# A change to a kernel

A Trainium2 kernel in raw Bass. Each change is traced through the code before it is run; then its result is given, and at the end why.

## The inputs

From the reference program:

~~~python
kernel_name = 'mk_adaln_d1_jaxref_r4_69b49a'
~~~

The reference program's inputs, by name, type and shape:

~~~text
L0_attn_out: float32 [4, 2048, 256]
L0_attn_Ww: float32 [256, 256]
L0_attn_Wr: float32 [256, 256]
L0_attn_decay: float32 [4]
L0_attn_log_alpha: float32 [4]
L0_ffn_w1_w: float32 [1024, 256]
L0_ffn_w1_s: float32 [1024]
L0_ffn_w2_w: float32 [1024, 256]
L0_ffn_w2_s: float32 [1024]
L0_ffn_h1_w: float32 [1024, 1024]
L0_ffn_h1_s: float32 [1024]
L0_ffn_h2_w: float32 [1024, 1024]
L0_ffn_h2_s: float32 [1024]
L0_ffn_w3_w: float32 [256, 1024]
L0_ffn_w3_s: float32 [256]
L0_c: float32 [4, 256]
L0_wmod: float32 [256, 1536]
~~~

## The kernel

This version passes the check below. Parts that the changes do not touch are left out, as marked.

~~~python
from contextlib import ExitStack
import numpy as np
import concourse.bass as bass
from concourse import mybir
F32 = mybir.dt.float32
F32R = mybir.dt.float32r
I32 = mybir.dt.int32
U16 = mybir.dt.uint16
ACT = mybir.ActivationFunctionType
ALU = mybir.AluOpType
AX = mybir.AxisListType
P = 128
B, T, D = 4, 2048, 256
H, DH, C = 4, 64, 64
HID = 1024
KT = D // P
HK = HID // P
NB = B // 2
NP = NB * (H // 2)
STEPS = T // C
TOK = NB * P
HB = C // 2
SB = 8
FS = SB - 1
FS_ROWS = {1: (7, 6), 2: (5, 4), 3: (3, 2, 1)}
FS_PARTS = len(FS_ROWS)
MASKS = 3
PASS = 12
BETWEEN = 3
BASES = 3
SQ = 32
SQS = P // SQ
READS = 16 * SQS
EPS = 1e-5
# ... lines 35 to 38 left out
BLOCKS = BLK_W3 + HK * KT
SLOT = 8
SLOTS = BLOCKS // SLOT
UNIT_SLOTS = 2
CO_E, CO_DIST, CO_ID = 0, 1, 2
CO_FIRST = CO_ID + P
CO_EYE = CO_FIRST
CO_SUB = CO_EYE + SB
CO_MASK = CO_SUB + HB // SB
CO_BLK = CO_MASK + MASKS * C
CO_UP = CO_BLK + 2
CO_TURN = CO_UP + C
CO_ROW = CO_TURN + P
CO_UNIT = CO_ROW + P
CO_N = CO_UNIT + HB
CHECKS = {0: (0,), 1: (1,), 2: (2, 3, 4), 3: (5,), 4: (6,), 5: (7, 8, 9, 10)}
WARM_START, WARM_CHAIN, WARM_LINK, WARM_FLAG, WARM_JUMP = 3, 4, 1, 2, 1
ROUNDS_ACT = {2: (4, 5)} | {3 + k: (6 + k,) for k in range(11)}
ROUNDS_POOL = {0: (0, 2), 1: (1, 3)} | {5 + k: (17 + k,) for k in range(5)}
def constants():
# ... lines 59 to 74 left out
    return c
def half(k):
    return slice(C * k, C * k + C)
def adaln_block(nc, x, wts, wv, wr, wmod, cT, scales, s3, decay, const, out):
    with ExitStack() as ctx:
        def sb(name, shape, dt=F32, c=ctx):
            return c.enter_context(nc.sbuf_tensor(name, [P] + list(shape), dt))
        def sem(name):
            return ctx.enter_context(nc.semaphore(name))
        def sems(name, n):
            return [sem(f"{name}{i}") for i in range(n)]
        main(nc, ctx, sb, sem, sems, x, wts, wv, wr, wmod, cT, scales, s3, decay, const, out)
def main(nc, ctx, sb, sem, sems, x, wts, wv, wr, wmod, cT, scales, s3, decay, const, out):
    pow_dram = nc.dram_tensor("decay_powers", (H, P), F32, kind="Internal").ap()
    h_dram, r_dram, x_dram = (nc.dram_tensor(k, (SQS, NP, SQS, SQ, SQ), F32, kind="Internal").ap() for k in ("h_squares", "r_squares", "x_squares"))
    duo = [ctx.enter_context(nc.psum_tensor(f"duo{i}", [P, 2, 512], F32)) for i in range(2)]
    solo = [ctx.enter_context(nc.psum_tensor(f"solo{i}", [P, 512], F32)) for i in range(2)]
    mlp = [ctx.enter_context(nc.psum_tensor(f"mlp{i}", [P, 512], F32)) for i in range(2)]
    wv_sb = sb("wv_sb", [KT, D])
    wr_turned = sb("wr_turned", [KT, D])
    scale_sb = sb("scale_sb", [4, HK])
    cb1 = sb("cb1", [KT, B])
    sbm = sb("sbm", [KT, B])
    with ExitStack() as before:
        w_raw = sb("w_raw", [BLOCKS, P], F32, before)
    w_hi = sb("w_hi", [BLOCKS, P], F32R)
    con = sb("con", [CO_N])
    mods = sb("mods", [NB, 4, D])
    sa, ca1, ga, gbs = (mods[:, :, k, :] for k in range(4))
    level_mask = sb("level_mask", [MASKS, 2, H // 2, C])
    intra_mask = sb("intra_mask", [2, NB, H // 2, C])
    head_decay = sb("head_decay", [H // 2, 2, C])
    tail_decay = sb("tail_decay", [H])
    chunk_decay = sb("chunk_decay", [H // 2])
    minus_half = sb("minus_half", [NB * H])
    flag_i = sb("flag_i", [1], I32)
    state = sb("state", [NP, 2, DH])
    rT = [sb(f"rT{i}", [NP, 2, C + 1]) for i in range(2)]
    xin = sb("xin", [NB, D])
    last = sb("last", [NB, D])
    slot_low = sb("slot_low", [SLOTS // UNIT_SLOTS])
    NPAIR = H // 2
    DEC_PAIR, DEC_ALL, DEC_ALPHA = slice(0, NPAIR), slice(NPAIR, NPAIR + H), slice(NPAIR + H, NPAIR + H + NPAIR)
    with ExitStack() as early:
        wmod_sb = sb("wmod_sb", [KT, 6 * D], F32, early)
        cT_sb = sb("cT_sb", [KT, B], F32, early)
        scT = sb("scT", [KT, B], F32, early)
        scB = sb("scB", [KT, B, C], F32, early)
# ... lines 123 to 130 left out
        powers = sb("powers", [H], F32, early)
        pow_row_sb = sb("pow_row_sb", [P], F32, early)
        hank = sb("hank", [H, C], F32, early)
        low_bits = sb("low_bits", [UNIT_SLOTS * SLOT * P], F32, early)
    act_hi = [sb(f"act_hi{i}", [HK, TOK], F32R) for i in range(2)]
    act_lo = [sb(f"act_lo{i}", [HK, TOK], F32R) for i in range(2)]
    xh, xl = (sb(k, [KT, TOK], F32R) for k in ("xh", "xl"))
    any_low = sb("any_low", [1])
    row_low = sb("row_low", [1])
    x_in, x_next = sem("x_in"), sem("x_next")
    decay_in, first_in, const_in, c_in, small_in = sem("decay_in"), sem("first_in"), sem("const_in"), sem("c_in"), sem("small_in")
    wmod_in, hi_in = sems("wmod_in", 2), sems("hi_in", SLOTS // UNIT_SLOTS)
    exp_ready, gamma_ready, pow_ready = sem("exp_ready"), sem("gamma_ready"), sem("pow_ready")
    pow_turned, pow_row, pow_out, pow_in, pow_full = sem("pow_turned"), sem("pow_row"), sem("pow_out"), sem("pow_in"), sem("pow_full")
    gate_done, gates_wide = sem("gate_done"), sem("gates_wide")
    rounded, checked, flag_col, flag_row, flag_set = sems("rounded", 2), sem("checked"), sem("flag_col"), sem("flag_row"), sem("flag_set")
    spread_done, mod_full, gates_spread, col_full = (sem(k) for k in (
        "spread_done", "mod_full", "gates_spread", "col_full"))
    shift_ready, gates_ready, cols_ready, near_tables, tables_ready, heads_ready, wr_ready = (sem(k) for k in (
        "shift_ready", "gates_ready", "cols_ready", "near_tables", "tables_ready", "heads_ready", "wr_ready"))
    pool_done, cleared, warm_set = sem("pool_done"), sem("cleared"), sem("warm_set")
    ident = con[:, CO_ID:CO_ID + P]
    st1 = sb("st1", [NB, 6])
    mv1 = sb("mv1", [NB, 2])
    ve1 = sb("ve1", [NB])
    rstd1 = sb("rstd1", [NB])
    h = sb("h", [NB, D])
    r = sb("r", [NB, D])
    ss = sb("ss", [NB * H])
    ssm = sb("ssm", [NB * H])
    rinv = sb("rinv", [NB * H])
# ... lines 162 to 166 left out
    intra = [sb(f"intra{i}", [2, NP, C]) for i in range(2)]
# ... lines 168 to 171 left out
    STAY, BACK = slice(0, NP), slice(NP, 2 * NP)
# ... lines 173 to 186 left out
    vn = sb("vn", [NP, 2, DH])
    o_state = sb("o_state", [NP, P])
# ... lines 189 to 214 left out
    low_ready, rows_ready, term_ready, sub_ready = sem("low_ready"), sem("rows_ready"), sem("term_ready"), sem("sub_ready")
    inv_ready, inv_t_ready, inv_moved, diag_ready = sem("inv_ready"), sem("inv_t_ready"), sem("inv_moved"), sem("diag_ready")
    step_full, step_ready, square_turned, square_ready = (sem(k) for k in (
        "step_full", "step_ready", "square_turned", "square_ready"))
    first_full, first_ready, rest_full, wide_ready = sem("first_full"), sem("first_ready"), sem("rest_full"), sem("wide_ready")
    mi_full, mi_ready, own_full, own_ready = sem("mi_full"), sem("mi_ready"), sem("own_full"), sem("own_ready")
    pred_full, inter_full, u_ready, vn_full, vn_ready, ds_full, state_ready = (sem(k) for k in (
        "pred_full", "inter_full", "u_ready", "vn_full", "vn_ready", "ds_full", "state_ready"))
    state_decayed = sem("state_decayed")
    o_state_ready, oT_ready, ao_full, ao_scaled, x1_ready = sem("o_state_ready"), sem("oT_ready"), sem("ao_full"), sem("ao_scaled"), sem("x1_ready")
    ln2_stats, ln2_mv, ln2_ve, ln2_rstd, xn2_ready = (sem(k) for k in (
        "ln2_stats", "ln2_mv", "ln2_ve", "ln2_rstd", "xn2_ready"))
    h2T_full, h2_ready, xh_ready, xl_ready = sem("h2T_full"), sem("h2_ready"), sem("xh_ready"), sem("xl_ready")
    l_full, l_act, l_ready = sems("l_full", 3), sems("l_act", 3), sems("l_ready", 3)
# ... lines 229 to 236 left out
    def listed(first, columns, between):
        items = list(first)
        for item in columns:
            items += [item] + between.get(item[:2], [])
        return items
    mixed = listed([("norm2", 0, 0), ("turn", 0, 0)], late + layers[:2 * HK], {
# ... lines 243 to 251 left out
        ("l2", 0): [("old", 0, 0), ("norm", 0, 2), ("flip", 0, 2)],
        ("l2", 1): [("keys", 0, 0)],
        ("l2", 2): [("join", 0, 0), ("wide", 0, 1), ("square", 0, 2)],
        ("l2", 3): [("length", 0, 2)],
        ("l2", 4): [("n", 3, 1), ("unit", 0, 2), ("state", 0, 0), ("flip", 1, 2)],
        ("l2", 5): [("residual", 0, 2), ("rg", 0, 1)],
        ("l2", 6): [("attn_out", 0, 0)],
    })
    alone = [(*item, 0) if len(item) == 2 else item for item in (
        ("check", 0), ("ready", 0), ("start", 0), ("spread", 0), ("tables", 0), ("gram", 0), ("heads", 0), ("check", 1), ("values", 0), ("gates", 0), ("warm", WARM_CHAIN),
        ("intra", 0), ("fs", 0), ("fs", 1), ("fs", 2), ("fs", 3), ("expand", 0), ("far", 0), ("stats", 0, 1), ("check", 2), ("n", 1),
        ("warm", WARM_LINK), ("n", 2), ("warm", WARM_LINK), ("n", 3), ("heads", 1), ("warm", WARM_LINK), ("norm", 0, 1), ("round", 0), ("square", 0, 1), ("length", 0, 1),
        ("solve", 0), ("check", 3), ("unit", 0, 1), ("wr", 0), ("keys", 0), ("solve", 1), ("start", 0, 1), ("check", 4), ("round", 1), ("residual", 0), ("state", 0),
        ("gram", 1, 1), ("rg", 0, 1), ("intra", 0, 1), ("check", 5), ("fs", 0, 1), ("attn_out", 0), ("values", 0, 1), ("pred", 0, 1), ("warm_end", WARM_FLAG))]
    opening = [(*item, 0) for item in (
        ("norm2", 0), ("turn", 0), ("fs", 1), ("flag", 0), ("u", 0), ("flag", 1), ("ln2", 0), ("ln2", 1), ("parts", 0), ("residual", 0),
        ("round", 2), ("silu", 0))]
    second = listed([], layers[:2 * HK], {
        ("l1", 0): [("fs", 2, 0)],
        ("l1", 2): [("fs", 3, 0)],
        ("l1", 4): [("expand", 0, 0), ("far", 0, 0)],
        ("l1", 7): [("n", 1, 0), ("stats", 0, 1)],
        ("l2", 0): [("round", 3, 0), ("n", 2, 0), ("norm", 0, 1)],
        ("l2", 1): [("round", 4, 0), ("n", 3, 0), ("keys", 0, 0), ("square", 0, 1)],
        ("l2", 2): [("round", 5, 0)],
        ("l2", 3): [("round", 6, 0), ("solve", 0, 0), ("length", 0, 1)],
        ("l2", 4): [("round", 7, 0), ("old", 0, 0), ("solve", 1, 0), ("unit", 0, 1)],
        ("l2", 5): [("round", 8, 0), ("state", 0, 0)],
        ("l2", 6): [("round", 9, 0), ("attn_out", 0, 0), ("start", 0, 1), ("rg", 0, 1)],
        ("l2", 7): [("round", 10, 0), ("values", 0, 1), ("norm2", 0, 1), ("gram", 0, 1), ("intra", 0, 1), ("residual", 0, 1)],
    })
    third = listed([], late + layers[:2 * HK], {
        ("l3", 0): [("round", 11, 0), ("fs", 0, 0)],
        ("l3", 1): [("round", 12, 0), ("pred", 0, 0), ("turn", 0, 0), ("u", 0, 0), ("fs", 1, 0)],
# ... lines 286 to 290 left out
        ("l3", 7): [("parts", 0, 0), ("silu", 0, 0), ("length", 0, 1), ("n", 2, 0), ("y", 0, 0), ("unit", 0, 1), ("y", 1, 0), ("n", 3, 0)],
        ("l1", 0): [("start", 0, 1)],
        ("l1", 2): [("gram", 0, 1), ("intra", 0, 1)],
        ("l1", 7): [("solve", 0, 0), ("fs", 0, 1), ("fs", 1, 1)],
        ("l2", 0): [("old", 0, 0), ("values", 0, 1), ("keys", 0, 0), ("fs", 2, 1)],
        ("l2", 1): [("solve", 1, 0), ("fs", 3, 1), ("expand", 0, 1), ("stats", 0, 2)],
        ("l2", 2): [("state", 0, 0), ("norm", 0, 2), ("flip", 0, 2)],
        ("l2", 3): [("far", 0, 1), ("n", 1, 1), ("square", 0, 2)],
        ("l2", 4): [("length", 0, 2), ("attn_out", 0, 0)],
        ("l2", 5): [("n", 2, 1), ("unit", 0, 2), ("flip", 1, 2), ("residual", 0, 2), ("rg", 0, 1)],
        ("l2", 7): [("n", 3, 1)],
    })
    def low_halves(words):
        return words.bitcast(U16).rearrange("p (n two) -> p two n", two=2)[:, 0, :]
# ... lines 305 to 317 left out
    def of_step(name, k, n):
        return n - 1 if name == "l3" else n
    def begun(n, items):
        if items is mixed:
            return min(n + 2, STEPS) if isinstance(n, int) else n + 2
        return 3 if items is third else n + 1
    def first_step(step):
        step(0, 0, alone)
        step(1, 1, opening)
    def run(eng, step):
        step(1, 1, second)
        step(2, 2, third)
        passes = (STEPS - 5) // PASS
        with nc.Fori(0, passes, engines=(eng.engine,), hint_back_edge=True) as i:
            for j in range(PASS):
                step(PASS * i + 3 + j, (3 + j) % (2 * BASES), mixed)
        for n in range(3 + PASS * passes, STEPS + 2):
            step(n, n % (2 * BASES), mixed)
    def after(eng, semaphore, value):
        if not isinstance(value, int) or value > 0:
            eng.wait_ge(semaphore, value)
    def tokens(dram, c, t):
        rows = slice(t * C, (t + 1) * C) if isinstance(t, int) else bass.ds(t * C, C)
        return dram[c::2, rows, :].rearrange("b p d -> p b d")
    def by_square(blocks):
        return blocks.rearrange("p (c q n) -> p c q n", c=SQS, n=SQ)
    def second_one(a):
        return isinstance(a, int) and a == 1
    def x_of(a):
        return y if second_one(a) else xin
    def h_of(a):
        return x1[1] if second_one(a) else h
    def turned_h(a):
        return mlp[0][:] if second_one(a) else duo[0][:, 0, :]
    def turned_r(a):
        return mlp[1][:] if second_one(a) else duo[0][:, 1, :]
    def grams(a, e):
        bank = mlp[e] if second_one(a) else duo[1][:, e, :]
        return bank[:, 0:NP * (C + 1)].rearrange("p (q n) -> p q n", n=C + 1)
    gated = [mlp[0], mlp[1], solo[0]]
    def y_bank(k, items):
        return solo[1] if k == 1 and items is mixed else mlp[k]
    def nth(n, k):
        return HK * n - (HK - 1 - k)
    blocks = [(q, c, e) for q in range(NP) for c, e in ((0, 0), (1, 1), (0, 1), (1, 0))]
    quarters = [(e, q, c, i) for e in range(2) for q in range(NP) for c in range(2) for i in range(2)]
    def quarter(c, i):
        return slice(C * c + HB * i, C * c + HB * i + HB)
    def of_head(ap):
        return ap.rearrange("p (k n) -> p k n", n=HB)
    pair_of = [(b, hp) for b in range(NB) for hp in range(H // 2)]
    UNITS = 3 * HK + 2 * NB
    unit = {key[:2]: u for u, key in enumerate(layers)} | {("y", b): 3 * HK + 2 * b for b in range(NB)}
    def units_done(m, u):
        return UNITS * m - (UNITS - 1 - u)
    def store_last(eng, c):
        for b in range(NB):
            eng.wait_ge(y_last[b], 1)
            eng.dma_start(tokens(out, c, STEPS - 1)[:, b:b + 1, :], y[half(c), b:b + 1, :]).then_inc(y_out, 16)
    with nc.Block() as block:
        @block.sync
        def _(sp):
            def load(parts):
                for dst, blk, count in parts:
                    sp.dma_start(w_full[:, dst:dst + count, :],
                                 wts[blk // SLOT].rearrange("p (b n) -> p b n", n=P)[:, blk % SLOT:blk % SLOT + count, :]).then_inc(w_in, 32 // len(parts))
# ... lines 384 to 396 left out
            def load_late(m):
                for k in range(HK):
                    if k == 0:
                        sp.wait_ge(l_full[1], nth(m, HK - 1))
                    else:
                        sp.wait_ge(l_full[2], nth(m, k - 1))
                    load([(0, BLK_H2 + HK * k, HK)])
            def load_last(m):
                for k in range(NB):
                    if k == 0:
                        sp.wait_ge(l_full[2], nth(m, HK - 1))
                    else:
                        sp.wait_ge(y_full[k - 1], m)
                    load([(0, BLK_W3, SLOT)])
                    sp.wait_ge(y_half[k], m)
                    load([(0, BLK_W3 + SLOT, SLOT)])
            def program(general):
                run(sp, lambda *args: step(general, *args))
            def keys(p):
                kg_rows = kg[p][:].rearrange("p (b q) e d -> p b (q e d)", b=NB)
                for c in range(2):
                    sp.dma_start(kg_rows[C * c + 1:C * c + C], r[C * c:C * c + C - 1]).then_inc(keys_in, 16)
                    sp.dma_start(kg_rows[C * c:C * c + 1], last[C * c:C * c + 1]).then_inc(keys_in, 16)
            def last_token(n):
                sp.wait_ge(keys_in, 64 * (n + 1))
                for c in range(2):
                    sp.dma_start(last[C * c:C * c + 1], r[C * c + C - 1:C * c + C]).then_inc(last_in, 16)
            def move_inverse(a):
                sp.wait_ge(inv_t_ready, a + 1)
                for c in range(2):
                    sp.dma_start(first_inv_t[half(1 - c)], square_t[half(c)]).then_inc(inv_moved, 16)
            def turn_squares(blocks, dram, rows, done, out, into):
                sp.dma_start(dram.rearrange("c q i p n -> (i p) (c q) n"), blocks.rearrange("p (m n) -> p m n", n=SQ)).then_inc(out, 16)
                sp.wait_ge(out, 16 * done)
                for c in range(SQS):
                    sp.dma_start(rows[SQ * c:SQ * c + SQ].rearrange("p (m n) -> p m n", n=SQ), dram[c].rearrange("q i p n -> p (q i) n")).then_inc(into, 16)
            def move_normed(n):
                sp.wait_ge(xn2_turned, n - 2)
                turn_squares(x_blocks, x_dram, x_rows, n - 2, x_out, x_rows_in)
            def move_blocks(a):
                sp.wait_ge(v_full, a)
                sp.wait_ge(h_turned, a - 3)
                turn_squares(h_blocks, h_dram, hT[:].rearrange("p b k n -> p (b k n)"), a - 3, h_out, hT_in)
                sp.wait_ge(r_turned, a - 3)
                turn_squares(r_blocks, r_dram, r_rows, a - 3, r_out, rT_in)
            def load_tokens(t):
                for c in range(2):
                    sp.dma_start(xin[half(c)], tokens(x, c, t)).then_inc(x_in, 16)
            def attention(a, p):
                sp.wait_ge(base_ready, a + 1)
                if not isinstance(a, int) or a + 1 < STEPS:
                    load_tokens(a + 1)
                sp.wait_ge(r_ready, a + 1)
                keys(p)
                last_token(a)
            def step(general, n, g, items):
# ... lines 453 to 455 left out
                if whole or 2 <= n <= STEPS + 1:
# ... lines 457 to 467 left out
                    else:
                        sp.wait_ge(y_ready, n - 1)
                        for c in range(2):
                            sp.dma_start(tokens(out, c, n - 2), y[half(c)]).then_inc(y_out, 16)
                if general and (whole or n <= STEPS):
                    load_layers(n)
# ... lines 474 to 482 left out
            for i in range(SLOTS // UNIT_SLOTS):
# ... lines 484 to 489 left out
                if i == 1:
                    for c in range(2):
                        sp.dma_start(y[half(c)], tokens(x, c, 1)).then_inc(x_next, 16)
                if i == 4:
                    sp.wait_ge(cleared, 1)
# ... lines 495 to 511 left out
        def _(pool):
            def rsqrt(dst, src, done):
                pool.tensor_tensor(dst[:], src[:], minus_half[:, 0:src.shape[1]], ALU.pow).then_inc(done, 1)
            def stats(a):
                pool.wait_ge(ln1_ve, a + 1)
                rsqrt(rstd1, ve1, ln1_rstd)
            def length(a):
                pool.wait_ge(ss_floor, a + 1)
                rsqrt(rinv, ssm, rinv_ready)
            def masked(dst, mask, e):
                return pool.tensor_tensor(dst[:, e].rearrange("p (b q) n -> p b (q n)", b=NB),
                                          gram[:, e].rearrange("p (b q) n -> p b (q n)", b=NB),
                                          level_mask[:, mask, e].rearrange("p q n -> p (q n)").unsqueeze(1).to_broadcast([P, NB, P]), ALU.mult)
            def step(n, g, items):
                def part(name, k, a, phase):
# ... lines 527 to 578 left out
                    if (name == "lead" or name == "solve" and k == 0) and items is not alone:
                        pool.wait_ge(inter_full, a)
                        by_head = state[:].rearrange("p (b q) c d -> p b q (c d)", b=NB)
                        pool.tensor_tensor(by_head, by_head, chunk_decay[:].unsqueeze(1).unsqueeze(3).to_broadcast([P, NB, H // 2, 2 * DH]),
# ... lines 583 to 609 left out
        def _(act):
            def block_diagonal(a):
                act.wait_ge(rest_full, a + 1)
                after(act, own_full, a)
                after(act, mi_full, a)
                for i in range(2):
                    ins = act.activation(diag[:, :, HB * i:HB * (i + 1)], of_head(duo[1][:, 1, 0:2 * NP * HB]), ACT.Copy, scale=con[:, CO_BLK + i:CO_BLK + i + 1])
                    ins.then_inc(diag_ready if i else wide_ready, 1)
            def new_values(a):
                act.wait_ge(vn_full, a + 1)
                act.copy(vn[:].rearrange("p q e n -> p (q e n)"), solo[1][:]).then_inc(vn_ready, 1)
            def step(n, g, items):
                def part(name, k, a, phase):
# ... lines 623 to 675 left out
                    if name == "lead" or name == "solve" and k == 0:
                        act.wait_ge(own_full, now)
                        act.copy(vn[:].rearrange("p q e n -> p (q e n)"), solo[1][:]).then_inc(own_ready, 1)
                        act.wait_ge(mi_full, now)
                        act.activation(mi[:].rearrange("p k n -> p (k n)"), duo[0][:, 1, 2 * NP * HB:4 * NP * HB], ACT.Copy, scale=-1.0).then_inc(mi_ready, 1)
                    if name == "old":
                        act.wait_ge(inter_full, a)
                        act.copy(o_state[:].rearrange("p (b q) n -> p b (q n)", b=NB), duo[1][:, :, NP * DH:2 * NP * DH]).then_inc(o_state_ready, 1)
                    if name == "join" or name == "solve" and k == 1:
                        new_values(a)
# ... lines 686 to 700 left out
                    if name == "l1":
# ... lines 702 to 704 left out
                        act.activation(gate[k % 2][:], gated[k % 3][:, 0:TOK], ACT.Silu,
                                       scale=scale_sb[:, 0, k:k + 1]).then_inc(l_act[0], 1)
                        for j in ([k - 1] if k > 0 else []) + ([k] if k == HK - 1 else []):
                            act.wait_ge(prod_ready, nth(n, j))
# ... lines 709 to 735 left out
            for c in range(2):
                shifted = bass.AP(pow_dram.tensor, pow_dram.offset, [[1, C], [P, H], [1, C]])
                act.dma_start(hank[half(c)], shifted).then_inc(pow_in, 16)
            first_step(step)
            run(act, step)
            store_last(act, 1)
        @block.vector
        def _(dve):
            def norm_stats(src, st, mv, ve, count, stats_done, mv_done, ve_done):
                for b in range(NB):
                    ins = dve.bn_stats(st[:, b, :], src[:, b, :])
                ins.then_inc(stats_done, 1)
                dve.wait_ge(const_in, 16)
                dve.wait_ge(stats_done, count)
                for b in range(NB):
                    ins = dve.bn_aggr(mv[:, b, :], st[:, b, :])
                ins.then_inc(mv_done, 1)
                dve.wait_ge(mv_done, count)
                dve.tensor_scalar(ve[:], mv[:, :, 1], EPS, None, ALU.add).then_inc(ve_done, 1)
            def norm(name, nxt):
                a = nxt - 1
                if name == "stats":
# ... lines 758 to 782 left out
                if name == "unit":
                    dve.wait_ge(rinv_ready, nxt)
                    dve.tensor_tensor(r[:].rearrange("p b (h d) -> p (b h) d", h=H), h_of(a)[:].rearrange("p b (h d) -> p (b h) d", h=H),
                                      rinv[:].unsqueeze(2).to_broadcast([P, NB * H, DH]), ALU.mult).then_inc(r_ready, 1)
            def first_part(a):
                dve.wait_ge(first_full, a + 1)
                dve.transpose(square_t[:].rearrange("p k n -> p (k n)"), duo[1][:, 0, 0:2 * NP * HB]).then_inc(square_turned, 1)
                dve.tensor_tensor(first_two[:], first_inv_t, of_head(duo[1][:, 0, 2 * NP * HB:4 * NP * HB]), ALU.subtract).then_inc(first_ready, 1)
                dve.wait_ge(const_in, 16)
                dve.wait_ge(square_turned, a + 1)
                dve.tensor_tensor(square_t[:], square_t[:], con[:, CO_UNIT:CO_UNIT + HB].unsqueeze(1).to_broadcast([P, 2 * NP, HB]),
                                  ALU.add).then_inc(square_ready, 1)
            def first_part_moved(a):
                squares, terms = slice(0, NP * HB), slice(NP * HB, 2 * NP * HB)
                dve.wait_ge(first_full, a + 1)
                dve.tensor_tensor(first_two[:, BACK], square_t[:, BACK], of_head(duo[0][:, 0, terms]), ALU.subtract)
                dve.tensor_tensor(first_two[:, STAY], first_inv_t[:, STAY], of_head(duo[1][:, 0, terms]), ALU.subtract).then_inc(first_ready, 1)
                dve.wait_ge(first_ready, a + 1)
                dve.transpose(square_t[:, STAY].rearrange("p k n -> p (k n)"), duo[1][:, 0, squares])
                dve.transpose(square_t[:, BACK].rearrange("p k n -> p (k n)"), duo[0][:, 0, squares]).then_inc(square_turned, 1)
                dve.wait_ge(const_in, 16)
                dve.wait_ge(square_turned, a + 1)
                dve.tensor_tensor(square_t[:], square_t[:], con[:, CO_UNIT:CO_UNIT + HB].unsqueeze(1).to_broadcast([P, 2 * NP, HB]),
                                  ALU.add).then_inc(square_ready, 1)
            def step_part(a):
                dve.wait_ge(step_full, a + 1)
                dve.tensor_copy(step_nt[:].rearrange("p k n -> p (k n)"), duo[0][:, 0, 0:2 * NP * HB])
                dve.transpose(step_n.rearrange("p k n -> p (k n)"), duo[0][:, 0, 0:2 * NP * HB]).then_inc(step_ready, 1)
            def step(n, g, items):
                def low_part(layer, k):
                    dve.tensor_tensor(act_lo[layer % 2][:, k, :], full[k % 2][:], act_hi[layer % 2][:, k, :].bitcast(F32),
                                      ALU.subtract).then_inc(l_ready[layer], 1)
                def part(name, k, a, phase):
# ... lines 816 to 844 left out
                    if name == "keys":
                        dve.wait_ge(keys_in, 64 * now)
                        by_head = kg[p][:].rearrange("p (b q) e d -> p b (q e) d", b=NB)
                        dve.tensor_tensor(by_head, by_head,
                                          tail_decay[:].unsqueeze(1).unsqueeze(3).to_broadcast([P, NB, H, DH]), ALU.mult).then_inc(kg_ready, 1)
                    if name == "intra":
                        if items is alone:
# ... lines 852 to 856 left out
                    if name == "u":
                        dve.wait_ge(v_ready, now)
                        dve.wait_ge(pred_full, a)
                        by_head = v[p][:].rearrange("p b (q e d) -> p e (b q) d", e=2, d=DH)
                        dve.tensor_tensor(by_head, by_head, duo[0][:, :, 0:NP * DH].rearrange("p e (q d) -> p e q d", q=NP), ALU.subtract).then_inc(u_ready, 1)
                    if name == "fs" and k == 0:
                        dve.wait_ge(near_ready, now)
# ... lines 864 to 895 left out
                        first_part(a)
                    if name == "join" and (not isinstance(n, int) or n + 1 < STEPS):
                        first_part_moved(n + 1)
                    if name == "state":
                        by_chunk = "p q (c n) -> p c q n"
                        outputs = duo[0][:, :, 0:NP * C].rearrange("p c (q n) -> p c q n", n=C)
                        change = duo[0][:, :, NP * C:NP * C + NP * DH].rearrange("p c (q d) -> p c q d", d=DH)
                        o, s = o_state[:].rearrange(by_chunk, c=2), state[:].rearrange("p q c d -> p c q d")
                        dve.wait_ge(ds_full, now)
                        if items is alone:
                            dve.tensor_copy(o, outputs).then_inc(oT_ready, 1)
                            dve.tensor_copy(s, change).then_inc(state_ready, 1)
                        else:
                            dve.wait_ge(o_state_ready, a)
                            dve.tensor_tensor(o, o, outputs, ALU.add).then_inc(oT_ready, 1)
                            dve.wait_ge(state_decayed, a)
                            dve.tensor_tensor(s, s, change, ALU.add).then_inc(state_ready, 1)
                    if name == "attn_out":
                        xo = x1[g % 2]
                        dve.wait_ge(base_ready, now)
                        dve.wait_ge(ao_full, now)
                        dve.tensor_tensor(xo[:], duo[1][:, 0, :].rearrange("p (b n) -> p b n", b=NB),
# ... lines 918 to 970 left out
            def heads():
                dve.wait_ge(pow_full, 2)
                for e in range(2):
                    for c in range(2):
                        row_pow = solo[1][half(e), e * NPAIR * C:(e + 1) * NPAIR * C].rearrange("p (q n) -> p q n", n=C)
                        ins = dve.tensor_copy(head_decay[half(e), :, c, :], row_pow)
                ins.then_inc(heads_ready, 1)
            def flag(k):
                if k == 0:
                    dve.wait_ge(checked, SLOTS // UNIT_SLOTS)
                    dve.tensor_reduce(any_low[:], slot_low[:], AX.X, ALU.max).then_inc(flag_col, 1)
                if k == 1:
                    dve.wait_ge(flag_row, 1)
                    dve.tensor_reduce(row_low[0:1, :], duo[1][0:1, 1, 0:P], AX.X, ALU.max).then_inc(flag_col, 1)
                    dve.wait_ge(flag_col, 2)
                    dve.tensor_scalar(flag_i[0:1, :], row_low[0:1, :], 0.0, None, ALU.is_gt).then_inc(flag_set, 1)
            def columns():
                dve.wait_ge(col_full, 1)
                for k in range(KT):
                    dve.tensor_copy(sbm[:, k, :], mlp[0][:, B * k:B * k + B])
                    ins = dve.tensor_scalar(cb1[:, k, :], mlp[0][:, B * (KT + k):B * (KT + k + 1)], 1.0, None, ALU.add)
                ins.then_inc(cols_ready, 1)
# ... lines 993 to 1027 left out
        def _(pe):
            def program(general):
                run(pe, lambda *args: step(general, *args))
            def first_term(m, c, to):
                return pe.matmul(of_head(duo[0][half(to), 0, 0:2 * NP * HB])[:, m, :], cross[half(c), m // NP, m % NP, :], inv[half(c), m, :], start=True, stop=True)
            def square_and_term(m, rows):
                return pe.matmul(duo[1][rows, 0, :].rearrange("p (t k n) -> p t k n", t=2, n=HB)[:, :, m, :], step_nt[rows, m, :],
                                 step_and_inv[rows, :, m, :], start=True, stop=True)
            def stay_or_back(e, q, c, i):
                rows, m = quarter(c, i), e * NP + q
                bank, to = (duo[0], quarter(1 - c, i)) if e else (duo[1], rows)
                return pe.matmul(bank[to, 0, 0:2 * NP * HB].rearrange("p (t k n) -> p t k n", t=2, n=HB)[:, :, q, :], step_nt[rows, m, :],
                                 step_and_inv[rows, :, m, :], start=True, stop=True)
            def inner(m, c):
                return pe.matmul(of_head(duo[0][half(c), 1, 2 * NP * HB:4 * NP * HB])[:, m, :], far[half(c), m // NP, m % NP, :],
                                 diag[half(c), m, HB:C], start=True, stop=True)
            def own(p, m, c):
                e, (b, hp) = m // NP, pair_of[m % NP]
                hd = 2 * hp + e
                return pe.matmul(solo[1][half(c), m % NP * P + DH * e:m % NP * P + DH * e + DH], diag[half(c), m, :],
                                 v[p][half(c), b, hd * DH:(hd + 1) * DH], start=m == 0, stop=m == 2 * NP - 1)
            def old_state(b, hp, c, e):
                q, col = b * (H // 2) + hp, NP * DH + (2 * hp + c) * C
                return pe.matmul(duo[1][half(1 - e), b, col:col + C], state[half(e), q, c, :], rg[half(e), q, c, :], start=True, stop=True)
            def corner(m, e, q, c):
                return pe.matmul(solo[1][quarter(c, 1), q * P + DH * e:q * P + DH * e + DH], mi[quarter(c, 0), m, :],
                                 vn[quarter(c, 0), q, e, :], start=False, stop=True, skip_group_check=True)
            def warm(count, bank, cols=512):
                for _ in range(count * 512 // cols):
                    pe.matmul(bank[:, 0:cols], o_state[:, 0, :], o_state[:].rearrange("p q n -> p (q n)")[:, 0:cols], start=True, stop=True)
            def step(general, n, g, items):
                def weights_in(m, u):
                    pe.wait_ge(w_in, 32 * units_done(m, u))
                def product(dst, w, parts, is_first, is_last):
                    for i, part in enumerate(parts):
                        general_ops = (w[1], part.bitcast(F32)) if general else (w[0], part)
                        mm = pe.matmul(dst, *general_ops, start=is_first and i == 0, stop=is_last and i == 1)
                    return mm
# ... lines 1066 to 1139 left out
                def part(name, k, a, phase):
# ... lines 1141 to 1169 left out
                    if name == "flag" and k == 0:
                        pe.wait_ge(flag_col, 1)
                        pe.transpose(duo[1][0:1, 1, 0:P], any_low[:], ident).then_inc(flag_row, 1)
                        warm(WARM_JUMP, duo[1][:, 0, :])
                    if name == "ready":
                        pe.wait_ge(small_in, 5 * 16)
                    if name == "tables":
                        pe.wait_ge(pow_in, 32)
                        pe.wait_ge(const_in, 16)
                        flat = hank[:].rearrange("p h n -> p (h n)")
                        pe.matmul(solo[0][:, 0:H * C], con[:, CO_TURN:CO_TURN + P], flat, start=True, stop=True).then_inc(pow_full, 1)
                    if name == "heads" and k == 0:
                        flat = hank[:].rearrange("p h n -> p (h n)")
                        pe.matmul(solo[1][:, 0:H * C], con[:, CO_ROW:CO_ROW + P], flat, start=True, stop=True).then_inc(pow_full, 1)
                    if name == "start":
                        pe.wait_ge(h_ready, now)
# ... lines 1186 to 1198 left out
                    if name == "values":
# ... lines 1200 to 1205 left out
                        if items is mixed:
# ... lines 1207 to 1209 left out
                            pe.wait_ge(ao_scaled, n)
                            pe.wait_ge(state_ready, n)
                        for b in range(NB):
                            for kt in range(KT):
# ... lines 1214 to 1227 left out
                    if name == "pred":
                        pe.wait_ge(const_in, 16)
                        if items is mixed and isinstance(n, int):
                            pe.wait_ge(ao_scaled, n)
                            pe.wait_ge(state_ready, n)
                        if items is not mixed:
                            pe.wait_ge(hT_ready, now if items is alone else begun(n, items))
                            pe.wait_ge(rT_ready, now if items is alone else begun(n, items))
                        if items is alone:
                            pe.wait_ge(state_ready, a)
                        for q, c, e in blocks:
                            mm = pe.matmul(duo[0][half(c), e, q * DH:(q + 1) * DH], rT[p][half(e), q, c, 0:C],
                                           state[half(e), q, c, :], start=True, stop=True)
                        mm.then_inc(pred_full, 1)
                    if name == "n":
                        pe.wait_ge(const_in, 16)
                        if k == 1:
                            pe.wait_ge(cross_ready, now)
                            pe.wait_ge(inv_ready, now)
                            if items is third:
                                pe.wait_ge(state_ready, a)
                        if k == 2:
                            pe.wait_ge(step_ready, now)
# ... lines 1251 to 1253 left out
                        if k == 3:
                            pe.wait_ge(wide_ready if items is mixed else square_ready, now)
                            pe.wait_ge(first_ready, now)
                            if items is mixed:
                                pe.wait_ge(vn_ready, a)
                        if k == 3 and items is mixed:
                            for q in range(NP):
# ... lines 1261 to 1274 left out
                    if name == "join":
# ... lines 1276 to 1282 left out
                        for e in range(2):
                            for q in range(NP):
# ... lines 1285 to 1287 left out
                                if has_next:
                                    for i in range(2):
                                        for c in range(2):
                                            last_terms = stay_or_back(e, q, c, i)
                        last_corner.then_inc(vn_full, 1)
                        if has_next:
                            last_terms.then_inc(first_full, 1)
                    if name == "lead" or name == "solve" and k == 0:
# ... lines 1296 to 1305 left out
                        else:
                            pe.wait_ge(rg_ready, a)
                            pe.wait_ge(u_ready, a)
                        for m in range(2 * NP):
                            for c in range(2):
# ... lines 1311 to 1320 left out
                        if items is not alone:
                            last_old.then_inc(inter_full, 1)
                        if with_next:
                            last_first.then_inc(step_full, 1)
                        last_inner.then_inc(mi_full, 1)
                    if name == "solve" and k == 1:
# ... lines 1327 to 1329 left out
                        for e, q, c, i in quarters:
                            if i == 0:
                                mm = corner(e * NP + q, e, q, c)
                        mm.then_inc(vn_full, 1)
                    if name == "state":
                        pe.wait_ge(const_in, 16)
                        pe.wait_ge(kg_ready, now)
                        pe.wait_ge(vn_ready, now)
                        for q, c, e in blocks:
                            pe.matmul(duo[0][half(1 - e), c, q * C:(q + 1) * C], vn[half(c), q, e, :], intra[p][half(c), e, q, :], start=True, stop=True)
                        for q, c, e in blocks:
                            mm = pe.matmul(duo[0][half(e), c, NP * C + q * DH:NP * C + (q + 1) * DH], kg[p][half(c), q, e, :],
                                           vn[half(c), q, e, :], start=True, stop=True)
                        mm.then_inc(ds_full, 1)
                    if name == "attn_out":
                        if items is alone:
                            pe.wait_ge(wr_ready, 1)
                        pe.wait_ge(oT_ready, now)
                        for b in range(NB):
                            for hp in range(H // 2):
# ... lines 1350 to 1352 left out
                    if name == "turn" and items is not mixed:
                        if items is opening:
                            pe.wait_ge(vn_ready, n)
                        pe.wait_ge(xn2_ready, n)
                        for kt in range(KT):
# ... lines 1358 to 1361 left out
            def shift(b):
                for k in range(KT):
                    mm = pe.matmul(duo[1][:, b, :], scB[:, k, 2 * b:2 * b + 2, :].rearrange("p b n -> p (b n)"), wmod_sb[:, k, 0:2 * D],
                                   start=k == 0, stop=k == KT - 1)
                mm.then_inc(mod_full, 1)
# ... lines 1367 to 1388 left out
INPUTS = ("x", "wts", "wv", "wr", "wmod", "cT", "scales", "s3", "decay", "const")
def kernel(**inputs):
# ... lines 1391 to 1393 left out
    def turned(w):
        o, i = w.shape
        return w.reshape(o // P, P, i // P, P).transpose(3, 0, 2, 1).reshape(P, -1, P)
# ... lines 1397 to 1415 left out
    aps = [nc.dram_tensor(f"in_{k}", arrays[k].shape, F32, kind="ExternalInput").ap() for k in INPUTS]
    out = nc.dram_tensor("out_y", (B, T, D), F32, kind="ExternalOutput").ap()
# ... lines 1418 to 1421 left out
~~~

## The check

Each version is built for the chip and then run in the instruction-level simulator with its race detector on. The run must end, and the outputs must be finite and agree with the reference within bounds. A version can fail by a data race, a semaphore race, a deadlock, NaN or inf, wrong values, a read of memory that it has not written, or a refusal by the build. The simulator fills memory that was never written with NaN and refuses most reads of bytes that still belong to an earlier tile. The race detector takes semaphore waits and drains, with what follows from them, as order. Queue order serves between TensorE's matmuls and transposes, except in the row-tile case below; on another engine it does not order a compute instruction's write after an earlier compute instruction's read, whatever the distance. It also counts as data races, when nothing orders them, two engines on one PSUM bank and 32-partition quadrant, reads included; two matmuls from different row tiles of one tiling mode into one bank and quadrant; and two Pool instructions in which different Q7 cores both read or both write the same 16 partitions, the cores being counted from each operand's start partition. A wait on an engine's compute instruction covers its earlier compute instructions. Most reads of SBUF or PSUM bytes last written under another tensor's name are refused, padding included.

## Change 1, to the kernel above

~~~diff
--- before.py
+++ after.py
@@ -90,17 +90,17 @@
     duo = [ctx.enter_context(nc.psum_tensor(f"duo{i}", [P, 2, 512], F32)) for i in range(2)]
     solo = [ctx.enter_context(nc.psum_tensor(f"solo{i}", [P, 512], F32)) for i in range(2)]
     mlp = [ctx.enter_context(nc.psum_tensor(f"mlp{i}", [P, 512], F32)) for i in range(2)]
-    wv_sb = sb("wv_sb", [KT, D])
-    wr_turned = sb("wr_turned", [KT, D])
-    scale_sb = sb("scale_sb", [4, HK])
-    cb1 = sb("cb1", [KT, B])
-    sbm = sb("sbm", [KT, B])
     with ExitStack() as before:
         w_raw = sb("w_raw", [BLOCKS, P], F32, before)
     w_hi = sb("w_hi", [BLOCKS, P], F32R)
+    wv_sb = sb("wv_sb", [KT, D])
+    wr_turned = sb("wr_turned", [KT, D])
     con = sb("con", [CO_N])
+    scale_sb = sb("scale_sb", [4, HK])
     mods = sb("mods", [NB, 4, D])
     sa, ca1, ga, gbs = (mods[:, :, k, :] for k in range(4))
+    cb1 = sb("cb1", [KT, B])
+    sbm = sb("sbm", [KT, B])
     level_mask = sb("level_mask", [MASKS, 2, H // 2, C])
     intra_mask = sb("intra_mask", [2, NB, H // 2, C])
     head_decay = sb("head_decay", [H // 2, 2, C])
@@ -113,6 +113,8 @@
     xin = sb("xin", [NB, D])
     last = sb("last", [NB, D])
     slot_low = sb("slot_low", [SLOTS // UNIT_SLOTS])
+    any_low = sb("any_low", [1])
+    row_low = sb("row_low", [1])
     NPAIR = H // 2
     DEC_PAIR, DEC_ALL, DEC_ALPHA = slice(0, NPAIR), slice(NPAIR, NPAIR + H), slice(NPAIR + H, NPAIR + H + NPAIR)
     with ExitStack() as early:
@@ -134,9 +136,10 @@
         low_bits = sb("low_bits", [UNIT_SLOTS * SLOT * P], F32, early)
     act_hi = [sb(f"act_hi{i}", [HK, TOK], F32R) for i in range(2)]
     act_lo = [sb(f"act_lo{i}", [HK, TOK], F32R) for i in range(2)]
+    st1 = sb("st1", [NB, 6])
+    mv1 = sb("mv1", [NB, 2])
+    ve1 = sb("ve1", [NB])
     xh, xl = (sb(k, [KT, TOK], F32R) for k in ("xh", "xl"))
-    any_low = sb("any_low", [1])
-    row_low = sb("row_low", [1])
     x_in, x_next = sem("x_in"), sem("x_next")
     decay_in, first_in, const_in, c_in, small_in = sem("decay_in"), sem("first_in"), sem("const_in"), sem("c_in"), sem("small_in")
     wmod_in, hi_in = sems("wmod_in", 2), sems("hi_in", SLOTS // UNIT_SLOTS)
@@ -150,9 +153,6 @@
         "shift_ready", "gates_ready", "cols_ready", "near_tables", "tables_ready", "heads_ready", "wr_ready"))
     pool_done, cleared, warm_set = sem("pool_done"), sem("cleared"), sem("warm_set")
     ident = con[:, CO_ID:CO_ID + P]
-    st1 = sb("st1", [NB, 6])
-    mv1 = sb("mv1", [NB, 2])
-    ve1 = sb("ve1", [NB])
     rstd1 = sb("rstd1", [NB])
     h = sb("h", [NB, D])
     r = sb("r", [NB, D])
@@ -218,8 +218,8 @@
         "step_full", "step_ready", "square_turned", "square_ready"))
     first_full, first_ready, rest_full, wide_ready = sem("first_full"), sem("first_ready"), sem("rest_full"), sem("wide_ready")
     mi_full, mi_ready, own_full, own_ready = sem("mi_full"), sem("mi_ready"), sem("own_full"), sem("own_ready")
-    pred_full, inter_full, u_ready, vn_full, vn_ready, ds_full, state_ready = (sem(k) for k in (
-        "pred_full", "inter_full", "u_ready", "vn_full", "vn_ready", "ds_full", "state_ready"))
+    pred_full, inter_full, u_ready, vn_full, vn_ready, ds_full, grown_full, state_ready = (sem(k) for k in (
+        "pred_full", "inter_full", "u_ready", "vn_full", "vn_ready", "ds_full", "grown_full", "state_ready"))
     state_decayed = sem("state_decayed")
     o_state_ready, oT_ready, ao_full, ao_scaled, x1_ready = sem("o_state_ready"), sem("oT_ready"), sem("ao_full"), sem("ao_scaled"), sem("x1_ready")
     ln2_stats, ln2_mv, ln2_ve, ln2_rstd, xn2_ready = (sem(k) for k in (
@@ -255,13 +255,13 @@
         ("l2", 3): [("length", 0, 2)],
         ("l2", 4): [("n", 3, 1), ("unit", 0, 2), ("state", 0, 0), ("flip", 1, 2)],
         ("l2", 5): [("residual", 0, 2), ("rg", 0, 1)],
-        ("l2", 6): [("attn_out", 0, 0)],
+        ("l2", 6): [("attn_out", 0, 0), ("grow", 0, 0)],
     })
     alone = [(*item, 0) if len(item) == 2 else item for item in (
         ("check", 0), ("ready", 0), ("start", 0), ("spread", 0), ("tables", 0), ("gram", 0), ("heads", 0), ("check", 1), ("values", 0), ("gates", 0), ("warm", WARM_CHAIN),
         ("intra", 0), ("fs", 0), ("fs", 1), ("fs", 2), ("fs", 3), ("expand", 0), ("far", 0), ("stats", 0, 1), ("check", 2), ("n", 1),
         ("warm", WARM_LINK), ("n", 2), ("warm", WARM_LINK), ("n", 3), ("heads", 1), ("warm", WARM_LINK), ("norm", 0, 1), ("round", 0), ("square", 0, 1), ("length", 0, 1),
-        ("solve", 0), ("check", 3), ("unit", 0, 1), ("wr", 0), ("keys", 0), ("solve", 1), ("start", 0, 1), ("check", 4), ("round", 1), ("residual", 0), ("state", 0),
+        ("solve", 0), ("check", 3), ("unit", 0, 1), ("wr", 0), ("keys", 0), ("solve", 1), ("start", 0, 1), ("check", 4), ("round", 1), ("residual", 0), ("state", 0), ("grow", 0),
         ("gram", 1, 1), ("rg", 0, 1), ("intra", 0, 1), ("check", 5), ("fs", 0, 1), ("attn_out", 0), ("values", 0, 1), ("pred", 0, 1), ("warm_end", WARM_FLAG))]
     opening = [(*item, 0) for item in (
         ("norm2", 0), ("turn", 0), ("fs", 1), ("flag", 0), ("u", 0), ("flag", 1), ("ln2", 0), ("ln2", 1), ("parts", 0), ("residual", 0),
@@ -276,7 +276,7 @@
         ("l2", 2): [("round", 5, 0)],
         ("l2", 3): [("round", 6, 0), ("solve", 0, 0), ("length", 0, 1)],
         ("l2", 4): [("round", 7, 0), ("old", 0, 0), ("solve", 1, 0), ("unit", 0, 1)],
-        ("l2", 5): [("round", 8, 0), ("state", 0, 0)],
+        ("l2", 5): [("round", 8, 0), ("state", 0, 0), ("grow", 0, 0)],
         ("l2", 6): [("round", 9, 0), ("attn_out", 0, 0), ("start", 0, 1), ("rg", 0, 1)],
         ("l2", 7): [("round", 10, 0), ("values", 0, 1), ("norm2", 0, 1), ("gram", 0, 1), ("intra", 0, 1), ("residual", 0, 1)],
     })
@@ -294,7 +294,7 @@
         ("l1", 7): [("solve", 0, 0), ("fs", 0, 1), ("fs", 1, 1)],
         ("l2", 0): [("old", 0, 0), ("values", 0, 1), ("keys", 0, 0), ("fs", 2, 1)],
         ("l2", 1): [("solve", 1, 0), ("fs", 3, 1), ("expand", 0, 1), ("stats", 0, 2)],
-        ("l2", 2): [("state", 0, 0), ("norm", 0, 2), ("flip", 0, 2)],
+        ("l2", 2): [("state", 0, 0), ("grow", 0, 0), ("norm", 0, 2), ("flip", 0, 2)],
         ("l2", 3): [("far", 0, 1), ("n", 1, 1), ("square", 0, 2)],
         ("l2", 4): [("length", 0, 2), ("attn_out", 0, 0)],
         ("l2", 5): [("n", 2, 1), ("unit", 0, 2), ("flip", 1, 2), ("residual", 0, 2), ("rg", 0, 1)],
@@ -899,15 +899,20 @@
                     if name == "state":
                         by_chunk = "p q (c n) -> p c q n"
                         outputs = duo[0][:, :, 0:NP * C].rearrange("p c (q n) -> p c q n", n=C)
-                        change = duo[0][:, :, NP * C:NP * C + NP * DH].rearrange("p c (q d) -> p c q d", d=DH)
-                        o, s = o_state[:].rearrange(by_chunk, c=2), state[:].rearrange("p q c d -> p c q d")
+                        o = o_state[:].rearrange(by_chunk, c=2)
                         dve.wait_ge(ds_full, now)
                         if items is alone:
                             dve.tensor_copy(o, outputs).then_inc(oT_ready, 1)
-                            dve.tensor_copy(s, change).then_inc(state_ready, 1)
                         else:
                             dve.wait_ge(o_state_ready, a)
                             dve.tensor_tensor(o, o, outputs, ALU.add).then_inc(oT_ready, 1)
+                    if name == "grow":
+                        change = duo[0][:, :, NP * C:NP * C + NP * DH].rearrange("p c (q d) -> p c q d", d=DH)
+                        s = state[:].rearrange("p q c d -> p c q d")
+                        dve.wait_ge(grown_full, now)
+                        if items is alone:
+                            dve.tensor_copy(s, change).then_inc(state_ready, 1)
+                        else:
                             dve.wait_ge(state_decayed, a)
                             dve.tensor_tensor(s, s, change, ALU.add).then_inc(state_ready, 1)
                     if name == "attn_out":
@@ -1336,11 +1341,13 @@
                         pe.wait_ge(kg_ready, now)
                         pe.wait_ge(vn_ready, now)
                         for q, c, e in blocks:
-                            pe.matmul(duo[0][half(1 - e), c, q * C:(q + 1) * C], vn[half(c), q, e, :], intra[p][half(c), e, q, :], start=True, stop=True)
+                            mm = pe.matmul(duo[0][half(1 - e), c, q * C:(q + 1) * C], vn[half(c), q, e, :], intra[p][half(c), e, q, :], start=True, stop=True)
+                        mm.then_inc(ds_full, 1)
+                    if name == "grow":
                         for q, c, e in blocks:
                             mm = pe.matmul(duo[0][half(e), c, NP * C + q * DH:NP * C + (q + 1) * DH], kg[p][half(c), q, e, :],
                                            vn[half(c), q, e, :], start=True, stop=True)
-                        mm.then_inc(ds_full, 1)
+                        mm.then_inc(grown_full, 1)
                     if name == "attn_out":
                         if items is alone:
                             pe.wait_ge(wr_ready, 1)
~~~

### Trace

1. The hunks in order.
- Hunk 1: `wv_sb`, `wr_turned`, `scale_sb`, `cb1`, `sbm` move from before `w_raw` to after `w_hi`. Shapes are unchanged; SBUF addresses shift.
- Hunks 2 to 4: `any_low`, `row_low` move before the `early` stack; `st1`, `mv1`, `ve1` move to between `act_lo` and `xh, xl`.
- Hunk 5: new semaphore `grown_full`.
- Hunks 6 to 9: item `grow` is added. In `mixed` it follows `attn_out` at ("l2", 6). In `alone`, `second` and `third` it directly follows `state`.
- Hunk 10: the DVE part `state` keeps the `outputs` read (`duo[0]`, columns 0:256) behind `ds_full`; the `change` read (columns 256:512) moves to `grow`, behind `grown_full`.
- Hunk 11: PE increments `ds_full` after the first matmul group. The second group moves to `grow`, has no wait of its own and increments `grown_full`.

2. Numbers. NB = 2, NP = 2 * 2 = 4, C = DH = 64, so NP * C = 256 and NP * C + NP * DH = 512. `duo[0]` is [128, 2, 512] fp32. One index of the middle dimension is 512 * 4 = 2048 bytes per partition, exactly one bank. So `duo[0][:, 0, :]` and `duo[0][:, 1, :]` are two banks, and `outputs` and `change` are the lower and upper halves of the same two banks.

3. What ordered these banks before. The passing version put `mm.then_inc(ds_full, 1)` on the last matmul of the second group. The Trainium skill, "TensorE: Matmul & The Clock Gate", states that matmuls start and end in program order, so that increment covered all 32 writes. `dve.wait_ge(ds_full, now)` therefore held both DVE reads until PE had finished with the banks. That cover is what hunk 11 removes.

4. First trip, `step(0, 0, alone)`, PE side. `blocks` has 4 * 4 = 16 entries, with (c, e) in (0,0), (1,1), (0,1), (1,0) for each q.
- `state`: waits `const_in` 16, `kg_ready`, `vn_ready`; 16 matmuls into `duo[0][half(1 - e), c, q * C:(q + 1) * C]`; the last raises `ds_full` from 0 to 1.
- `grow`, the next item in the list (`("state", 0), ("grow", 0)`): 16 matmuls into `duo[0][half(e), c, NP * C + q * DH:NP * C + (q + 1) * DH]`. For q = 0: (0,0) writes bank 0, partitions 0:64, columns 256:320; (1,1) bank 1, partitions 64:128; (0,1) bank 0, partitions 64:128; (1,0) bank 1, partitions 0:64. After four matmuls every quadrant of both banks has been written. q = 3 ends at column 512.
- Between `mm.then_inc(ds_full, 1)` and the first `grow` matmul the printed code holds no `wait_ge`: the body under `if name == "grow":` starts with the loop.

5. First trip, DVE side. `dve.wait_ge(ds_full, now)` passes at the increment of step 4. Then `dve.tensor_copy(o, outputs).then_inc(oT_ready, 1)` reads `duo[0][:, :, 0:256]`: all 128 partitions, both banks. Question: is this read ordered against the `grow` matmuls?
- Read after `grow`: this needs a DVE wait on `grown_full` or a later PE semaphore, and the wait on `grown_full` stands in the DVE part `grow`, after the copy. The wait on `ds_full` covers the last `state` matmul and earlier ones, not later ones.
- `grow` after the read: this needs a PE wait on `oT_ready` or a later DVE semaphore. The printed `pe.wait_ge(oT_ready, now)` is in `attn_out`, which in `alone` comes six items after `grow`. The waits on `kg_ready` and `vn_ready` precede `ds_full` and so precede the read.
Neither direction holds. The columns are disjoint, but the Trainium skill, "PSUM — Partial Sum Buffer", states that two engines on one bank and 32-partition quadrant collide even at different addresses, and the check counts exactly this as a data race. PE writing bank 0, partitions 0:64, and DVE reading bank 0, partitions 0:128, are unordered on every schedule. This is a data race in step 0. The head of PE's `part` (lines 1141 to 1169) is left out; the diff adds nothing there for the new name.

6. `second` and `third`. ("l2", 5) gives `state`, `grow` and ("l2", 2) gives `state`, `grow` back to back. DVE waits `ds_full` and `o_state_ready`, then `dve.tensor_tensor(o, o, outputs, ALU.add)` reads the same banks. `o_state_ready` comes from the ScalarE part `old`, behind `inter_full`, earlier than `state` on PE, so it says nothing about `grow`. The same conflict recurs on trips 1 and 2.

7. `mixed`, a middle trip and the last. `state` is at ("l2", 4); at ("l2", 6) PE runs `attn_out` with `pe.wait_ge(oT_ready, now)` and then `grow`. `oT_ready` is raised by the DVE read of `outputs`, so that wait closes the bank conflict for trips 3 onward. The operands `kg[p]` and `vn` were waited for in `state`, earlier on the PE queue. A later writer: `vn` is rewritten by ScalarE behind `own_full`, raised by later PE matmuls, which covers `grow`. The reload of `kg[p]` and parts between ("l2", 4) and ("l2", 6), such as `flip`, lie in lines left out.

8. Semaphore counts. `grown_full` gains 1 per `grow` on PE and DVE waits for `now`, the same value as for `ds_full`: 1 on the first chunk, rising by one per chunk, since each of the four lists holds one `state` and one `grow` with offset 0. `state_ready` still gains 1 per chunk. The gating of parts in the last steps is left out. Question: a cycle? DVE `grow` waits `grown_full` and `state_decayed`; PE `grow` waits on nothing, and Pool's decay follows `inter_full`, an earlier PE item. In `alone`, `pred` waits `state_ready` at a = 1 and stands after `grow` on the list. No deadlock shows in the printed lines.

9. Legality. No operand is new: the moved matmuls have 64 output columns in one bank with `start=True, stop=True`, and each DVE instruction has one PSUM input. `first_mm` clears bits and leaves data, so `outputs` keeps its values. `state` in `alone` is first written by `dve.tensor_copy(s, change)`, and the `pred` matmuls read it behind `state_ready`.

10. Layout. No tensor is added, so the space total moves only by padding. `w_hi` still directly follows the closed `before` stack and takes the place of `w_raw`. The five tensors of hunk 1 and `any_low`, `row_low` sit before `early` and share bytes with nothing freed. `st1`, `mv1`, `ve1` (48 + 16 + 8 bytes) now follow `act_lo`, at 4 * 8 * 256 * 4 = 32768 bytes after the start of the freed `early` space. `wmod_sb` alone is 2 * 1536 * 4 = 12288 bytes; `low_bits` is 2 * 8 * 128 * 4 = 8192 bytes; lines 123 to 130 are left out, so whether `st1` lands on `early` bytes cannot be formed. That stays a possible fault, of the race or stale-read kind, not a shown one.

11. Weighing. The bank conflict of step 5 is certain, arises on the very first chunk, and rests on printed lines. The overlap question of step 10 is only possible. Build refusal and deadlock show no cause. The forecast is a data race: the `grow` matmuls into `duo[0]` against `dve.tensor_copy(o, outputs)` on the same banks and quadrants in step 0.

Verdict before the run: it fails with a data race (chance of passing: 4 in 100).

### Result

The version failed with a data race.

~~~text
PsumBankConflict: PSUM bank conflict (core 0): DVE READ(duo0) and the earlier PE WRITE(duo0) both use PSUM bank 0, partitions 0-31, and nothing orders them: the earlier instruction is PE instruction #264 and engine DVE is only synchronized with PE instructions through #251.
Prior Instruction I-12624 :  PE Matmult out=[dt.float32@duo0_set+448:[[1024, 64], [1, 64]]] in=[dt.float32@vn_set+384:[[512, 64], [1, 64]], dt.float32@kg0_set+384:[[512, 64], [1, 64]]] start_tensor_calc=True stop_tensor_calc=True tile_size=(64, 64) tile_position=(0, 0) 
Current Instruction I-7822 : DVE TensorCopy wait:S[ds_full]>=1 out=[dt.float32@o_state_set:[[512, 128], [64, 2], [128, 4], [1, 64]]] in=[dt.float32@duo0_set:[[1024, 128], [512, 2], [1, 256]]]  update:S[oT_ready]++1
~~~

## Trying a fix

Step 5 found this. DVE holds PE through #251, the `ds_full` increment; PE #264 is the 13th `grow` matmul, q = 3, c = e = 0, at `duo0` column 256 + 192 = 448, bank 0. PE's `grow` needs an `oT_ready` wait, which serves all lists.

~~~diff
--- before.py
+++ after.py
@@ -1345,4 +1345,5 @@
                         mm.then_inc(ds_full, 1)
                     if name == "grow":
+                        pe.wait_ge(oT_ready, now)
                         for q, c, e in blocks:
                             mm = pe.matmul(duo[0][half(e), c, NP * C + q * DH:NP * C + (q + 1) * DH], kg[p][half(c), q, e, :],
~~~

The DVE read of `outputs` raises `oT_ready`, so `grow` now starts after it in every list; `attn_out` waits for the same count. DVE reaches that increment without `grown_full`, so no cycle shows. The remaining risk is left-out waits on `ds_full` that used to free `kg[p]`, or tensors that the layout move places on `early` bytes. Either could now surface as a race, so the chance is moderate. Chance of passing: 62 in 100.

The patched version passed the check.

The run confirms that the order cures the race under the check; nothing ran on a chip. In `alone`, `second` and `third` the second PE group gives up its overlap with DVE's read of `outputs`. In `mixed`, `attn_out` already waits for the same count, so the added wait brings no new order there. The forecast's worry about `ds_full` waits that freed `kg[p]` was a guess at left-out lines, and no race surfaced.

## Why change 1 failed

The rule, from the check and the Trainium skill, "PSUM — Partial Sum Buffer": two engines on one bank and quadrant need an order, even at disjoint columns. In the original kernel `ds_full` sat on the last of all 32 matmuls, which protected the read. A chip would be harmed wherever the accesses overlap: that page reports `PSUM_COLLISION`, status 1004 and wrong reads (not run for this kernel).

The trace in hindsight. The forecast was right, and step 5 decided it. One count is false: step 1 says "Hunks 6 to 9", "Hunk 10", "Hunk 11", and step 3 repeats "hunk 11"; the diff has ten hunks, so these are 6 to 8, 9 and 10. Step 7 is also false in placing the reload of `kg[p]` in lines left out: it is printed in `keys(p)`, which `attention` calls after its waits for `base_ready` and `r_ready`; only the call of `attention` is left out. The conflict of step 6 in `second` and `third` was not reported, since the run stopped in step 0; the added wait closes it too. Steps 5, 7, 8 and 10 touched left-out lines; step 7 took the `own_full` increment from them. The patched version keeps the moved `st1`, `mv1`, `ve1` and the place of `grow` in `mixed`, which settles the doubts of steps 7 and 10 for the check.

To carry over. When one semaphore over two matmul groups is split so that a reader starts after the first group, check whether the second group writes the same PSUM bank and quadrant. Do so in every schedule list, and look for an order in either direction, direct or through other waits: the second group after the read, as with the PE wait added here, or the read after the second group, as in the original kernel.
